# A change to a kernel

A Trainium2 kernel in raw Bass. Each change is traced through the code before it is run; then its result is given, and at the end why.

## The inputs

From the reference program:

~~~python
kernel_name = 'mk_xattn_seq_d1_seqx_r4_8f152c'
~~~

The reference program's inputs, by name, type and shape:

~~~text
x: float32 [8, 512, 256]
ctx_1024: float32 [8, 512, 256]
L0_xattn_scorer_logits: float32 [1, 512]
L0_xattn_ln1_g: float32 [256]
L0_xattn_ln1_b: float32 [256]
L0_xattn_c_attn_w: float32 [256, 768]
L0_xattn_c_attn_b: float32 [768]
L0_xattn_attn_proj_w: float32 [256, 256]
L0_xattn_attn_proj_b: float32 [256]
L0_xattn_lnx_g: float32 [256]
L0_xattn_lnx_b: float32 [256]
L0_xattn_q_attn_w: float32 [256, 256]
L0_xattn_q_attn_b: float32 [256]
L0_xattn_x_kv_w: float32 [256, 512]
L0_xattn_x_kv_b: float32 [512]
L0_xattn_x_proj_w: float32 [256, 256]
L0_xattn_x_proj_b: float32 [256]
L0_xattn_ln2_g: float32 [256]
L0_xattn_ln2_b: float32 [256]
L0_xattn_fc_w: float32 [256, 1024]
L0_xattn_fc_b: float32 [1024]
L0_xattn_mlp_proj_w: float32 [1024, 256]
L0_xattn_mlp_proj_b: float32 [256]
~~~

## The kernel

This version passes the check below. Parts that the changes do not touch are left out, as marked.

~~~python
from contextlib import ExitStack
import numpy as np
import concourse.bass as bass
from concourse import mybir
F32 = mybir.dt.float32
BF16 = mybir.dt.bfloat16
ACT = mybir.ActivationFunctionType
ALU = mybir.AluOpType
AX = mybir.AxisListType
P = 128
NB, T, H = 8, 512, 256
NH = 16
HD = H // NH
INNER = 4 * H
EPS = 1e-5
SCALE = HD ** -0.5
TB = T // P
HC = H // P
FC = INNER // P
GH = 4
NG = NH // GH
HP = NH // HC
VW = HD + 1
VROW = NH * VW + (32 - VW)
NEG = -3.0e38
STACK = 6 * HD
LAST = {"self": 0, "cross": 2}
KMAX = {"self": STACK, "cross": STACK + 3}
KALL = {kind: KMAX[kind] + 2 for kind in KMAX}
PARTS = {"q": (0, 1, 0, 1, 2, 0), "k": (0, 0, 1, 1, 0, 2)}
PAIRS = FC // 2
GELU_CUBIC = 0.044715
TP = 2
COLS = {}
for _name, _n in (("ln1_g", HC), ("ln1_b", HC), ("lnx_g", HC), ("lnx_b", HC), ("ln2_g", HC),
                  ("ln2_b", HC), ("q1", HC), ("k1", HC), ("q2", HC), ("k2", HC), ("fc_b", FC)):
    COLS[_name] = (sum(n for _, n in COLS.values()), _n)
NCOL = sum(n for _, n in COLS.values())
ROWS = ("v1", "proj1", "v2", "proj2", "mlp")
TILES = 3
GT = GH * TILES
BEATS = NG * GT
LEAD = GT + 6
PV_AT, ON_AT, MT_AFTER = {4: (0, 1), 7: (2, 3)}, 10, 2
BEAT = ("M", "S", "PV", "MT", "ON", "plan")
MAX_BANKS, EXP_BANKS = 3, 2
PLAN = {
# ... lines 48 to 55 left out
UNUSUAL = {
# ... lines 57 to 77 left out
EMPTY = (("Y", 0), ("X", NB))
OFFSET = {"L1": 1, "t1": 1, "q1": 1, "k1": 1, "v1": 1, "dq1": 1, "dk1": 1,
# ... lines 80 to 82 left out
FIRST, END = -1, NB + 2
# ... lines 84 to 96 left out
def other(name):
    return name[0] + ("2" if name[1] == "1" else "1")
class Attn:
    def __init__(self, kind, like, i):
        off = 0 if kind == "self" else -1
        self.kind, self.like, self.b = kind, like + off, i + off
        if kind == "self":
            self.n = 0 if self.like == 0 else 2 * self.b - 1
        else:
            self.n = 2 * NB - 1 if self.like == NB - 1 else 2 * self.b + 2
def attention_of(slot, like, i):
    if slot == "X":
        return Attn("self", like, i) if 0 <= like < NB else None
    return Attn("cross", like, i) if 1 <= like <= NB else None
def beside(slot, like, i, way):
    step = way if slot == ("X" if way < 0 else "Y") else 0
    there = ("Y" if slot == "X" else "X", like + step, i + step)
    return beside(*there, way) if there[:2] in EMPTY else there
# ... lines 115 to 117 left out
        def fixed(name, position, part=None):
            at, tile = around[1 + position // BEATS], position % BEATS
            if at is not None:
                yield name, tile if part is None else part, at.like, at.b, at, tile // GT
# ... lines 122 to 136 left out
def is_dense(name):
    return name not in ("M", "S", "PV", "R1", "R2", "R3", "L1", "u", "G", "y", "ma", "dR", "dq1", "dk1", "dq2", "dk2")
# ... lines 139 to 146 left out
    def __init__(self, like):
        self.like, self.within = like, {}
    def after(self, name, part):
        for key in (name, f"{name}.{part}"):
            self.within[key] = self.within.get(key, 0) + 1
    def __call__(self, name):
        return STARTED[self.like].get(name, 0) + self.within.get(name, 0)
def ordered(like, i):
    seen = Seen(like)
    for item in items(like, i):
        yield item, seen
        seen.after(item[0], item[1])
MAX_TILES = ((3,), (2,), (1, 0))
EXP_TILES = ((0,), (1,), (2, 3))
def widths(kind):
    return [min(T, P * (q + 1) + LAST[kind]) for q in range(TB)]
def block_kernel(nc, x, ctx, logits, w_qkv, w_proj1, w_q2, w_kv2, w_proj2, w_fc, w_mlp, cols, rows, out):
    with ExitStack() as stack:
        def sb(name, shape, dt=F32):
            return stack.enter_context(nc.sbuf_tensor(name, shape, dt))
        def sem(name):
            return stack.enter_context(nc.semaphore(name))
        max_scores = stack.enter_context(nc.psum_tensor("max_scores", [P, MAX_BANKS, T], F32))
        scores = stack.enter_context(nc.psum_tensor("scores", [P, EXP_BANKS, T], F32))
        pv_out = stack.enter_context(nc.psum_tensor("pv_out", [P, T], F32))
        dense = stack.enter_context(nc.psum_tensor("dense", [P, 2, T], F32))
        qkv_w = sb("qkv_w", [P, HC, 3 * H])
        proj1_w = sb("proj1_w", [P, HC, H])
        q2_w = sb("q2_w", [P, HC, H])
        kv2_w = sb("kv2_w", [P, HC, 2 * H])
        proj2_w = sb("proj2_w", [P, HC, H])
        fc_w = sb("fc_w", [P, HC, INNER])
        mlp_w = sb("mlp_w", [P, FC, H])
        col = sb("col", [P, NCOL])
        row = sb("row", [P, len(ROWS), H])
        ident = sb("ident", [P, P])
        ident_b = sb("ident_b", [P, P], BF16)
        mask = {"self": sb("mask_self", [P, P], BF16), "cross": sb("mask_cross", [P, P + 2], BF16)}
        minus_half = sb("minus_half", [P, TB])
        x_in = sb("x_in", [P, TB, H])
        hidden1 = sb("hidden1", [P, TB, H])
        hold = sb("hold", [P, TB, H])
        hidden2 = sb("hidden2", [P, TB, H])
        normed = sb("normed", [P, TB, H])
        attn_out = sb("attn_out", [P, TB, H])
        feat_a = sb("feat_a", [P, HC, T])
        feat_b = sb("feat_b", [P, HC, T])
        inner = sb("inner", [P, FC, T])
        key_bias = inner[0:1, 0, :]
        key_rest = inner[0:1, 1:3, :]
        key_parts = inner[0:1, 3:5, :].bitcast(BF16).rearrange("p a (b t) -> p (a b) t", t=T)
        signs_both = inner[0:3, 5, :].bitcast(BF16)
        signs = {"minus": signs_both[:, 0:T], "plus": signs_both[:, T:2 * T]}
        parts = {s: sb(f"parts_{s}", [P, 3, HC, T], BF16) for s in "qk"}
        rest = {s: sb(f"rest_{s}", [P, HC, T]) for s in "qk"}
        gelu_temp = [normed[:].rearrange("p t h -> p (t h)").rearrange("p (c t) -> p c t", t=T), rest["q"][:], rest["k"][:]]
        gelu_temp.append(gelu_temp[0])
        q_stack = [[sb(f"q_stack_{k}{h}", [KALL["cross"], NH // 2, T], BF16) for h in range(2)] for k in range(2)]
        k_stack = [[sb(f"k_stack_{k}{h}", [KALL["cross"], NH // 2, T], BF16) for h in range(2)] for k in range(2)]
        v_ones = [sb(f"v_ones_{k}", [P, TB, VROW]) for k in range(2)]
        row_max = sb("row_max", [P, 2, GH * TB])
        max_parts = sb("max_parts", [P, P], BF16)
        max_rows = sb("max_rows", [2 * GH * TB, P], BF16)
        WMAX = sum(widths("cross"))
        probs = sb("probs", [P, 2 * GH, WMAX])
# ... lines 212 to 218 left out
        shift = sb("shift", [P, TB])
        qkv_loaded = sem("qkv_loaded")
        weights_loaded = sem("weights_loaded")
        params_loaded = sem("params_loaded")
        consts_pool = sem("consts_pool")
        consts_dve = sem("consts_dve")
        const_rows_loaded = sem("const_rows_loaded")
        cross_rows_loaded = sem("cross_rows_loaded")
        x_loaded = sem("x_loaded")
        ctx_loaded = sem("ctx_loaded")
        resid_loaded = sem("resid_loaded")
        out_stored = sem("out_stored")
        stack_loaded = {n: [sem(f"{n}_stacked_{half}") for half in range(2)] for n in ("q1", "k1", "q2", "k2")}
# ... lines 232 to 246 left out
        hi = {n: sem(f"{n}_hi") for n in stack_loaded}
# ... lines 248 to 264 left out
        block = stack.enter_context(nc.Block())
        def wait(eng, sem_, value):
            if not (isinstance(value, int) and value <= 0):
                eng.wait_ge(sem_, value)
        def gate(eng, sem_, value):
            eng.wait_ge(sem_, value)
            eng.sem_inc(gates_passed, 1)
        def iterations(eng, body, after_first=None):
            for like in range(FIRST, END):
                body(like, like)
                if like == FIRST and after_first:
                    after_first()
# ... lines 277 to 287 left out
                return v_ready[name], b * 2 + part + 1
            if name in sum_ready:
                return sum_ready[name], b * 2 + part + 1
            if name == "f":
                return square_ready, b * FC + part + 1
            return out_ready, b * TB + part + 1
        def mask_of(kind, q):
            return mask[kind][:, 0:widths(kind)[q] - P * q]
        def prob_cols(kind):
            at, found = 0, []
            for k in range(TB):
                w = widths(kind)[TB - 1 - k]
                found.append((at, T - w, w))
                at += w
            return found
        @block.sync
        def _(sp):
            sp.dma_start(x_in[:], x[0].rearrange("(t p) h -> p t h", p=P)).then_inc(x_loaded, 16)
            sp.dma_start(col[:], cols).then_inc(params_loaded, 16)
            sp.dma_start(qkv_w[:], w_qkv.rearrange("(c p) n -> p c n", p=P)).then_inc(qkv_loaded, 16)
            sp.dma_start(row[:], rows.partition_broadcast(P)).then_inc(params_loaded, 16)
            sp.dma_start(key_bias[:], logits).then_inc(params_loaded, 16)
            for dst, src in ((proj1_w, w_proj1), (kv2_w, w_kv2), (q2_w, w_q2), (proj2_w, w_proj2),
                             (fc_w, w_fc), (mlp_w, w_mlp)):
                sp.dma_start(dst[:], src.rearrange("(c p) n -> p c n", p=P)).then_inc(weights_loaded, 16)
            sp.wait_ge(consts_pool, POOL_CONSTS)
            for turn_ in range(2):
                for half in range(2):
                    sp.dma_start(k_stack[turn_][half][KMAX["self"]:KALL["self"], :, :],
                                 signs["minus"][0:2, :].unsqueeze(1).to_broadcast([2, NH // 2, T])
                                 ).then_inc(const_rows_loaded, 16)
            def rows_for_cross(n):
                if n == 2:
                    sp.wait_ge(consts_dve, DVE_CONSTS)
                for half in range(2):
                    queries, keys = q_stack[n % 2][half], k_stack[n % 2][half]
                    if n == 2:
                        for dst, src in ((keys[KMAX["cross"]:KALL["cross"], :, :], signs["minus"][0:2, :]),
                                         (queries[STACK:KMAX["cross"], :, :], signs["plus"][:])):
                            sp.dma_start(dst, src.unsqueeze(1).to_broadcast([src.shape[0], NH // 2, T])
                                         ).then_inc(cross_rows_loaded, 16)
                        for r in range(3):
                            sp.dma_start(keys[STACK + r:STACK + r + 1, :, :],
                                         key_parts[0:1, r:r + 1, :].to_broadcast([1, NH // 2, T])).then_inc(cross_rows_loaded, 16)
                    elif n == 2 * NB - 1:
                        sp.dma_start(keys[STACK:KALL["cross"], :, :], k_stack[0][half][STACK:KALL["cross"], :, :]
                                     ).then_inc(cross_rows_loaded, 16)
                        sp.dma_start(queries[STACK:KMAX["cross"], :, :], q_stack[0][half][STACK:KMAX["cross"], :, :]
                                     ).then_inc(cross_rows_loaded, 16)
            def body(like, i):
                for (name, part, blike, b, at, g), seen in ordered(like, i):
                    if name == "dR":
                        wait(sp, resid_ready["R2"], seen("R2"))
                        sp.dma_start(hidden1[:], x[b].rearrange("(t p) h -> p t h", p=P)).then_inc(resid_loaded, 16)
                    if name == "tc" and part == HC - 1 and blike < NB - 1:
                        wait(sp, turned["tc"], (b + 1) * HC)
                        if blike + 2 < NB:
                            sp.dma_start(x_in[:], x[b + 2].rearrange("(t p) h -> p t h", p=P)).then_inc(x_loaded, 16)
                        else:
                            sp.dma_start(x_in[:], ctx[NB - 1].rearrange("(t p) h -> p t h", p=P)).then_inc(ctx_loaded, 16)
                    if name == "t1" and part == HC - 1:
                        wait(sp, turned["t1"], (b + 1) * HC)
                        if blike > 0:
                            sp.dma_start(x_in[:], ctx[b - 1].rearrange("(t p) h -> p t h", p=P)).then_inc(ctx_loaded, 16)
                        else:
                            sp.dma_start(x_in[:], x[1].rearrange("(t p) h -> p t h", p=P)).then_inc(x_loaded, 16)
                    if name in ("dq1", "dk1", "dq2", "dk2"):
                        name = name[1:]
                        kind = "self" if name[1] == "1" else "cross"
                        n = Attn(kind, blike + (kind == "cross"), b + (kind == "cross")).n
                        dst = (q_stack if name[0] == "q" else k_stack)[n % 2][part]
                        if kind == "cross":
                            sp.wait_ge(hi[name], (b + 1) * HC)
                        wait(sp, scores_made, (n - 1) * BEATS - (BEATS // 2 if part == 0 else 0))
                        if name == "k2" and part == 1:
                            rows_for_cross(n)
                        src = parts[name[0]]
                        for p_, ready in ((0, hi), (1, mid), (2, lo)):
                            if ready is not hi or kind == "self":
                                sp.wait_ge(ready[name], (b + 1) * HC)
                            for r, which in enumerate(PARTS[name[0]]):
                                if which == p_:
                                    sp.dma_start(dst[r * HD:(r + 1) * HD, :, :],
                                                 src[part * P // 2:(part + 1) * P // 2, p_].rearrange("p c t -> p (c t)")).then_inc(stack_loaded[name][part], 16)
                    if name == "MT":
                        sp.wait_ge(max_rows_ready, at.n * NG + g + 1)
                        sp.dma_start(q_stack[at.n % 2][g // 2][KMAX[at.kind]:KALL[at.kind], g % 2 * GH:(g % 2 + 1) * GH, :],
                                     max_rows[:]).then_inc(max_loaded, 16)
                    if name == "m":
                        sp.wait_ge(out_ready, b * TB + part + 1)
                        sp.dma_start(out[b, part * P:(part + 1) * P, :], hidden2[:, part, :]).then_inc(out_stored, 16)
            iterations(sp, body)
            sp.wait_ge(out_stored, NB * TB * 16)
        @block.tensor
        def _(pe):
            pe.wait_ge(consts_pool, POOL_CONSTS)
            pe.wait_ge(qkv_loaded, 16)
            def turn(dst, src, part, ready=None, before=0):
                for t in range(TB):
                    if ready and part == 0:
                        pe.wait_ge(ready, before + t + 1)
                    last = pe.transpose(dst[:, t * P:(t + 1) * P], src[:, t, part * P:(part + 1) * P], ident[:])
                return last
            def by_feature(dst, w, at, src):
                for c in range(HC):
                    last = pe.matmul(dst, w[:, c, at:at + P], src[:, c, :], start=(c == 0), stop=(c == HC - 1))
                return last
            def by_token(dst, src, w, at, t, some=range(HC), chunks=HC):
                for c in some:
                    last = pe.matmul(dst, src[:, c, t * P:(t + 1) * P], w[:, c, at:at + H],
                                     start=(c == 0), stop=(c == chunks - 1))
                return last
            def body(like, i):
                k = 0
                recent = [x_ for x_ in items(like - 1, i - 1) if is_dense(x_[0])] if like > FIRST else []
                def claim():
                    if len(recent) >= 2:
                        wait(pe, *released(recent[-2]))
                    return (BEFORE[like] + k) % 2
                for item in items(like, i):
                    name, part, blike, b, at, g = item
                    if name == "M":
                        head, r = part // TILES, part % TILES
                        if part in (0, BEATS // 2):
                            n = "1" if at.kind == "self" else "2"
                            for of in ("q" + n, "k" + n):
                                pe.wait_ge(stack_loaded[of][part // (BEATS // 2)], (at.b + 1) * 6 * 16)
                        if part == 0:
                            if at.kind == "self" and at.like == 0:
                                pe.wait_ge(const_rows_loaded, 4 * 16)
                                pe.wait_ge(consts_dve, 1)
                            if at.n in (2, 2 * NB - 1):
                                pe.wait_ge(cross_rows_loaded, (10 if at.n == 2 else 14) * 16)
                        half, head = head // (NH // 2), head % (NH // 2)
                        queries, keys = q_stack[at.n % 2][half], k_stack[at.n % 2][half]
                        rows_ = KMAX[at.kind]
                        W = widths(at.kind)
                        bank = part % MAX_BANKS
                        wait(pe, max_scores_read, at.n * BEATS + part + 1 - MAX_BANKS)
                        c0 = 0
                        for q in MAX_TILES[r]:
                            pe.matmul(max_scores[:, bank, c0:c0 + W[q]],
                                      queries[0:rows_, head, q * P:(q + 1) * P],
                                      keys[0:rows_, head, 0:W[q]], start=True, stop=False)
                            last = pe.matmul(max_scores[:, bank, c0 + q * P:c0 + W[q]], ident_b[:],
                                             mask_of(at.kind, q), start=False, stop=True)
                            c0 += W[q]
                        last.then_inc(max_scores_made, 1)
                    elif name == "S":
                        head, r = part // TILES, part % TILES
                        if part % GT == 0:
                            pe.wait_ge(max_loaded, (at.n * NG + g + 1) * 16)
                        rows_ = KALL[at.kind]
                        half, head = head // (NH // 2), head % (NH // 2)
                        queries, keys = q_stack[at.n % 2][half], k_stack[at.n % 2][half]
                        wait(pe, exp_done, at.n * BEATS + part + 1 - EXP_BANKS)
                        c0 = 0
                        for kb in EXP_TILES[r]:
                            _, q0, w = prob_cols(at.kind)[kb]
                            last = pe.matmul(scores[:, part % EXP_BANKS, c0:c0 + w],
                                             keys[0:rows_, head, kb * P:(kb + 1) * P],
                                             queries[0:rows_, head, q0:T], start=True, stop=True)
                            c0 += w
                        last.then_inc(scores_made, 1)
                    elif name == "PV":
                        pe.wait_ge(masked, at.n * NH * 2 + (g + 1) * GH * 2 - (TB - 1 - part))
                        if part == 0:
                            if g == 0:
# ... lines 456 to 518 left out
                if like == FIRST:
                    pe.wait_ge(weights_loaded, 6 * 16)
            iterations(pe, body)
        @block.scalar
        def _(act):
            act.wait_ge(consts_pool, POOL_CONSTS)
            nc.scalar.activation(o_turn[:, 0:TB], minus_half[:], ACT.Exp)
            act.wait_ge(params_loaded, 3 * 16)
            def column(name, part):
                at = COLS[name][0] + part
                return col[:, at:at + 1]
            def body(like, i):
                made = BEFORE[like]
                for (name, part, blike, b, at, g), seen in ordered(like, i):
                    if is_dense(name):
                        made = made + 1
                        d = dense[:, (BEFORE[like] + is_first[0]) % 2, :]
                        is_first[0] += 1
                    if name == "S":
                        head, r = part // TILES, part % TILES
                        if part % GT == 0:
                            wait(act, pv_done, at.n * NG + g - 1)
                        cols_ = prob_cols(at.kind)
                        c0, w = cols_[EXP_TILES[r][0]][0], sum(cols_[kb][2] for kb in EXP_TILES[r])
                        act.wait_ge(scores_made, at.n * BEATS + part + 1)
                        nc.scalar.activation(probs[:, head % (2 * GH), c0:c0 + w], scores[:, part % EXP_BANKS, 0:w],
                                             ACT.Exp, scale=SCALE).then_inc(exp_done, 1)
                    elif name == "PV" and part == TB - 1:
                        act.wait_ge(pv_done, at.n * NG + g + 1)
                        nc.scalar.copy(o_turn[:], pv_out[:]).then_inc(o_copied, 1)
                    elif name in ("t1", "tx", "t2"):
                        ln = {"t1": "ln1", "tx": "lnx", "t2": "ln2"}[name]
                        act.wait_ge(dense_made, made)
                        nc.scalar.activation((feat_a if name == "t1" else feat_b)[:, part, :], d, ACT.Identity,
                                             bias=column(ln + "_b", part), scale=column(ln + "_g", part)
                                             ).then_inc(turned[name], 1)
                    elif name in ("tc", "ta1", "ta2"):
                        act.wait_ge(dense_made, made)
                        nc.scalar.copy((feat_a if name == "tc" else feat_b)[:, part, :], d).then_inc(turned[name], 1)
                    elif name in hi:
                        if part == 0:
                            for n in "12":
                                for half in range(2):
                                    wait(act, stack_loaded[name[0] + n][half], seen(f"d{name[0]}{n}.{half}") * 96)
                        act.wait_ge(dense_made, made)
                        nc.scalar.activation(parts[name[0]][:, 0, part, :], d, ACT.Identity,
                                             bias=column(name, part)).then_inc(hi[name], 1)
                    elif name == "f":
                        act.wait_ge(dense_made, made)
                        nc.scalar.activation(inner[:, part, :], d, ACT.Identity,
                                             bias=column("fc_b", part)).then_inc(inner_ready, 1)
                        pair = part // 2
                        if part % 2 == 0:
                            wait(act, gelu_ready, b * PAIRS + (pair == 3))
                            if pair in (1, 2):
                                for n in "12":
                                    wait(act, lo["qk"[pair - 1] + n], seen("qk"[pair - 1] + n))
                        nc.scalar.activation(gelu_temp[pair][:, part % 2, :], d, ACT.Square,
                                             bias=column("fc_b", part)).then_inc(square_ready, 1)
                    elif name == "G":
                        act.wait_ge(cubic_ready, b * FC + 2 * part + 2)
                        nc.scalar.activation(gelu_temp[part], gelu_temp[part], ACT.Tanh,
                                             scale=GELU_CUBIC * (2 / np.pi) ** 0.5).then_inc(tanh_ready, 1)
            is_first = [0]
            def counted(like, i):
                is_first[0] = 0
                body(like, i)
            iterations(act, counted)
        @block.vector
        def _(dve):
            for turn_ in range(2):
                nc.vector.memset(v_ones[turn_][:], 1.0)
            nc.vector.memset(max_parts[:], 0.0)
            dve.wait_ge(consts_pool, POOL_CONSTS)
            nc.vector.tensor_copy(ident_b[:], ident[:]).then_inc(consts_dve, 1)
            def split_key_bias():
                dve.wait_ge(params_loaded, 3 * 16)
# ... lines 596 to 607 left out
            def column(name, part):
                at = COLS[name][0] + part
                return col[:, at:at + 1]
            def bias_row(name):
                return row[:, ROWS.index(name), :]
            def statistics(name, src, b, seen):
                wait(dve, norm_step["t1"], seen("L1") * 4)
                wait(dve, norm_step["tx"], seen("p1.1") * 4)
                wait(dve, norm_step["t2"], seen("p2.1") * 4)
                for t in range(TB):
                    last = nc.vector.bn_stats(stats[:, t, :], src[:, t, :])
                last.then_inc(stats_ready[name], 1)
                gate(dve, stats_ready[name], b + 1)
                for t in range(TB):
                    last = nc.vector.bn_aggr(mean_var[:, t, :], stats[:, t, :])
                last.then_inc(aggr_ready[name], 1)
            def body(like, i):
                made, k = BEFORE[like], 0
                for (name, part, blike, b, at, g), seen in ordered(like, i):
# ... lines 627 to 633 left out
                    elif name == "M":
                        j, r = part // TILES % GH, part % TILES
                        W = widths(at.kind)
# ... lines 637 to 652 left out
                    elif name == "MT":
                        dve.wait_ge(dense_made, made)
                        wait(dve, max_loaded, (at.n * NG + g) * 16)
                        nc.vector.tensor_copy(max_rows[:], d.bitcast(BF16)[0:2 * GH * TB, 0:P]).then_inc(max_rows_ready, 1)
                    elif name == "ON":
                        o = d.rearrange("p (q h e) -> p q h e", q=TB, h=GH)
# ... lines 659 to 665 left out
                    elif name in hi:
                        n = b * HC + part + 1
                        wait(dve, lo[name], b * HC)
                        wait(dve, lo[other(name)], seen(other(name)))
                        dve.wait_ge(hi[name], n)
                        nc.vector.scalar_tensor_tensor(out=rest[name[0]][:, part, :], in0=d, scalar=column(name, part),
                                                       in1=parts[name[0]][:, 0, part, :], op0=ALU.add,
# ... lines 673 to 685 left out
                    elif name in sum_ready:
                        h = hidden1 if name == "p1" else hidden2
                        dve.wait_ge(dense_made, made)
                        if part == 0:
                            dve.wait_ge(resid_ready["R1" if name == "p1" else "R2"], b + 1)
                            if name == "p2":
                                wait(dve, out_stored, seen("m") * 16)
                        hv, rv = (v[:, 2 * part:2 * part + 2, :].rearrange("p t h -> p (t h)")
                                  for v in (h, hidden1 if name == "p1" else hold))
# ... lines 695 to 714 left out
                        nc.vector.scalar_tensor_tensor(out=v, in0=gelu_temp[part], scalar=1.0, in1=v,
                                                       op0=ALU.add, op1=ALU.mult).then_inc(gelu_ready, 1)
            iterations(dve, body, split_key_bias)
        @block.gpsimd
        def _(pool):
            nc.gpsimd.memset(ident[:], 0.0).then_inc(consts_pool, 1)
            for kind in mask:
                nc.gpsimd.memset(mask[kind][:], 0.0).then_inc(consts_pool, 1)
            nc.gpsimd.memset(minus_half[:], -0.5).then_inc(consts_pool, 1)
            nc.gpsimd.memset(signs["minus"][:], -1.0).then_inc(consts_pool, 1)
            nc.gpsimd.memset(signs["plus"][:], 1.0).then_inc(consts_pool, 1)
            pool.wait_ge(consts_pool, 6)
            nc.gpsimd.affine_select(out=ident[:], in_=ident[:], compare_op=ALU.not_equal, fill=1.0, base=0,
                                    pattern=[[-1, P]], channel_multiplier=1).then_inc(consts_pool, 1)
            for kind in mask:
                nc.gpsimd.affine_select(out=mask[kind][:], in_=mask[kind][:], compare_op=ALU.is_ge, fill=NEG,
                                        base=LAST[kind], pattern=[[-1, P + LAST[kind]]],
                                        channel_multiplier=1).then_inc(consts_pool, 1)
            pool.wait_ge(consts_pool, POOL_CONSTS)
            def add_row(dst, src, name):
                return nc.gpsimd.tensor_tensor(dst, src, row[:, ROWS.index(name):ROWS.index(name) + 1, :]
                                               .to_broadcast([P, TB, H]), ALU.add)
            def normalise(name, dst, src, b):
                gate(pool, aggr_ready[name], b + 1)
                nc.gpsimd.tensor_scalar(var_eps[:], mean_var[:, :, 1], EPS, None, ALU.add).then_inc(norm_step[name], 1)
                pool.wait_ge(norm_step[name], b * 4 + 1)
                nc.gpsimd.tensor_tensor(rstd[:], var_eps[:], minus_half[:], ALU.pow).then_inc(norm_step[name], 1)
                pool.wait_ge(norm_step[name], b * 4 + 2)
                nc.gpsimd.tensor_tensor(mean_rstd[:], mean_var[:, :, 0], rstd[:], ALU.mult).then_inc(norm_step[name], 1)
                gate(pool, norm_step[name], b * 4 + 3)
                nc.gpsimd.tensor_scalar(shift[:], mean_rstd[:], -1.0, None, ALU.mult).then_inc(norm_step[name], 1)
                gate(pool, norm_step[name], b * 4 + 4)
                for t in range(TB):
                    nc.gpsimd.tensor_scalar(dst[:, t, :], src[:, t, :], rstd[:, t:t + 1], shift[:, t:t + 1],
                                            ALU.mult, ALU.add).then_inc(norm_ready[name], 1)
            def body(like, i):
                for (name, part, blike, b, at, g), seen in ordered(like, i):
                    if name == "R2":
                        pool.wait_ge(sum_ready["p1"], (b + 1) * TP)
                        wait(pool, sum_ready["p2"], seen("p2"))
                        add_row(hold[:], hidden1[:], "proj2").then_inc(resid_ready["R2"], 1)
                    elif name == "R1":
                        if blike == 0:
                            pool.wait_ge(params_loaded, 3 * 16)
                        pool.wait_ge(resid_loaded, (b + 1) * 16)
                        add_row(hidden1[:], hidden1[:], "proj1").then_inc(resid_ready["R1"], 1)
                    elif name == "L1":
                        normalise("t1", x_in, x_in, b)
                    elif name == "p1" and part == 1:
                        wait(pool, gelu_ready, seen("y"))
                        wait(pool, turned["t2"], seen("t2"))
                        normalise("tx", normed, hidden1, b)
                    elif name == "p2" and part == 1:
                        wait(pool, turned["tx"], seen("tx"))
                        normalise("t2", normed, hidden2, b)
                    elif name == "R3":
                        pool.wait_ge(norm_ready["t2"], (b + 1) * TB)
                        add_row(hidden2[:], hidden2[:], "mlp").then_inc(resid_ready["R3"], 1)
                    elif name in lo:
                        pool.wait_ge(mid[name], b * HC + part + 1)
                        nc.gpsimd.tensor_tensor(parts[name[0]][:, 2, part, :], rest[name[0]][:, part, :],
                                                parts[name[0]][:, 1, part, :], ALU.subtract).then_inc(lo[name], 1)
                    elif name == "S" and part % (2 * TILES) >= TILES:
                        gate(pool, exp_done, at.n * BEATS + part + 1)
                        s0 = (part // TILES - 1) % (2 * GH)
                        for kb in EXP_TILES[part % TILES]:
                            c0, q0, _ = prob_cols(at.kind)[kb]
                            v = probs[:, s0:s0 + 2, c0:c0 + P]
                            nc.gpsimd.affine_select(out=v, in_=v, compare_op=ALU.is_ge, fill=0.0,
                                                    base=q0 - kb * P + LAST[at.kind], pattern=[[0, 2], [1, P]],
                                                    channel_multiplier=-1).then_inc(masked, 1)
            iterations(pool, body)
DVE_CONSTS = 7
POOL_CONSTS = 9
def kernel(x, ctx_1024, L0_xattn_scorer_logits, L0_xattn_ln1_g, L0_xattn_ln1_b, L0_xattn_c_attn_w,
           L0_xattn_c_attn_b, L0_xattn_attn_proj_w, L0_xattn_attn_proj_b, L0_xattn_lnx_g, L0_xattn_lnx_b,
           L0_xattn_q_attn_w, L0_xattn_q_attn_b, L0_xattn_x_kv_w, L0_xattn_x_kv_b, L0_xattn_x_proj_w,
           L0_xattn_x_proj_b, L0_xattn_ln2_g, L0_xattn_ln2_b, L0_xattn_fc_w, L0_xattn_fc_b,
           L0_xattn_mlp_proj_w, L0_xattn_mlp_proj_b):
    import concourse.bacc as bacc
    from concourse.bass_utils import run_bass_kernel_spmd
    def split_order(w):
        lead = w.shape[:-1]
        w = w.reshape(*lead, 2, HP // 2, HC, HD)
        return np.moveaxis(w, (-4, -3, -2, -1), (-3, -1, -4, -2)).reshape(*lead, H)
    def by_partition(v):
        return np.reshape(v, (-1, P)).T
    qkv, qkv_b = np.asarray(L0_xattn_c_attn_w), np.asarray(L0_xattn_c_attn_b)
    kv, kv_b = np.asarray(L0_xattn_x_kv_w), np.asarray(L0_xattn_x_kv_b)
    q2, q2_b = np.asarray(L0_xattn_q_attn_w), np.asarray(L0_xattn_q_attn_b)
    columns = {"ln1_g": L0_xattn_ln1_g, "ln1_b": L0_xattn_ln1_b, "lnx_g": L0_xattn_lnx_g,
               "lnx_b": L0_xattn_lnx_b, "ln2_g": L0_xattn_ln2_g, "ln2_b": L0_xattn_ln2_b,
               "q1": split_order(qkv_b[:H]), "k1": split_order(qkv_b[H:2 * H]), "q2": split_order(q2_b),
               "k2": split_order(kv_b[:H]), "fc_b": L0_xattn_fc_b}
    arrays = {
        "in_x": x, "in_ctx": ctx_1024, "in_logits": L0_xattn_scorer_logits,
        "in_w_qkv": np.concatenate([split_order(qkv[:, :H]), split_order(qkv[:, H:2 * H]), qkv[:, 2 * H:]], 1),
        "in_w_proj1": L0_xattn_attn_proj_w,
        "in_w_q2": split_order(q2),
        "in_w_kv2": np.concatenate([split_order(kv[:, :H]), kv[:, H:]], 1),
        "in_w_proj2": L0_xattn_x_proj_w, "in_w_fc": L0_xattn_fc_w, "in_w_mlp": L0_xattn_mlp_proj_w,
        "in_cols": np.concatenate([by_partition(np.asarray(columns[n])) for n in COLS], 1),
        "in_rows": np.stack([qkv_b[2 * H:], np.asarray(L0_xattn_attn_proj_b), kv_b[H:],
                             np.asarray(L0_xattn_x_proj_b), np.asarray(L0_xattn_mlp_proj_b)]),
    }
    arrays = {n: np.ascontiguousarray(a) for n, a in arrays.items()}
    nc = bacc.Bacc("TRN2", target_bir_lowering=False, num_devices=1, dynamic_dma_scratch_size=1024)
    args = [nc.dram_tensor(n, a.shape, mybir.dt.from_np(a.dtype), kind="ExternalInput").ap()
            for n, a in arrays.items()]
    args.append(nc.dram_tensor("out_y", (NB, T, H), F32, kind="ExternalOutput").ap())
    block_kernel(nc, *args)
    return run_bass_kernel_spmd(nc, [arrays], core_ids=[0]).results[0]["out_y"]
~~~

## The check

Each version is built for the chip and then run in the instruction-level simulator with its race detector on. The run must end, and the outputs must be finite and agree with the reference within bounds. A version can fail by a data race, a semaphore race, a deadlock, NaN or inf, wrong values, a read of memory that it has not written, or a refusal by the build. The simulator fills memory that was never written with NaN and refuses most reads of bytes that still belong to an earlier tile.

## Change 1, to the kernel above

~~~diff
--- before.py
+++ after.py
@@ -22,11 +22,16 @@
 HP = NH // HC
 VW = HD + 1
 VROW = NH * VW + (32 - VW)
-NEG = -3.0e38
 STACK = 6 * HD
 LAST = {"self": 0, "cross": 2}
-KMAX = {"self": STACK, "cross": STACK + 3}
-KALL = {kind: KMAX[kind] + 2 for kind in KMAX}
+KMAX = STACK + 3
+KALL = KMAX + 2
+STEP = 5
+STEPS = -(-(P - 1) // STEP)
+KSTEP = KALL + STEPS
+STEP_Q = [2.0 ** (50 - 25 * i) for i in range(STEP)]
+STEP_K = [-2.0 ** (25 * j - 52) for j in range(1, STEP + 1)]
+LOADS = {"q": 7, "k": 6}
 PARTS = {"q": (0, 1, 0, 1, 2, 0), "k": (0, 0, 1, 1, 0, 2)}
 PAIRS = FC // 2
 GELU_CUBIC = 0.044715
@@ -181,7 +186,7 @@
         row = sb("row", [P, len(ROWS), H])
         ident = sb("ident", [P, P])
         ident_b = sb("ident_b", [P, P], BF16)
-        mask = {"self": sb("mask_self", [P, P], BF16), "cross": sb("mask_cross", [P, P + 2], BF16)}
+        no_max = sb("no_max", [2, P], BF16)
         minus_half = sb("minus_half", [P, TB])
         x_in = sb("x_in", [P, TB, H])
         hidden1 = sb("hidden1", [P, TB, H])
@@ -195,14 +200,17 @@
         key_bias = inner[0:1, 0, :]
         key_rest = inner[0:1, 1:3, :]
         key_parts = inner[0:1, 3:5, :].bitcast(BF16).rearrange("p a (b t) -> p (a b) t", t=T)
+        step_q = inner[0:STEPS, 6, :].bitcast(BF16)[:, 0:T]
+        no_bias = inner[0:3, 6, :].bitcast(BF16)[:, T:2 * T]
+        step_k = inner[0:STEPS, 7, :].bitcast(BF16)[:, 0:LAST["cross"] + T]
         signs_both = inner[0:3, 5, :].bitcast(BF16)
         signs = {"minus": signs_both[:, 0:T], "plus": signs_both[:, T:2 * T]}
         parts = {s: sb(f"parts_{s}", [P, 3, HC, T], BF16) for s in "qk"}
         rest = {s: sb(f"rest_{s}", [P, HC, T]) for s in "qk"}
         gelu_temp = [normed[:].rearrange("p t h -> p (t h)").rearrange("p (c t) -> p c t", t=T), rest["q"][:], rest["k"][:]]
         gelu_temp.append(gelu_temp[0])
-        q_stack = [[sb(f"q_stack_{k}{h}", [KALL["cross"], NH // 2, T], BF16) for h in range(2)] for k in range(2)]
-        k_stack = [[sb(f"k_stack_{k}{h}", [KALL["cross"], NH // 2, T], BF16) for h in range(2)] for k in range(2)]
+        q_stack = [[sb(f"q_stack_{k}{h}", [KSTEP, NH // 2, T], BF16) for h in range(2)] for k in range(2)]
+        k_stack = [[sb(f"k_stack_{k}{h}", [KSTEP, NH // 2, T], BF16) for h in range(2)] for k in range(2)]
         v_ones = [sb(f"v_ones_{k}", [P, TB, VROW]) for k in range(2)]
         row_max = sb("row_max", [P, 2, GH * TB])
         max_parts = sb("max_parts", [P, P], BF16)
@@ -222,7 +230,7 @@
         params_loaded = sem("params_loaded")
         consts_pool = sem("consts_pool")
         consts_dve = sem("consts_dve")
-        const_rows_loaded = sem("const_rows_loaded")
+        const_rows_loaded = [sem(f"const_rows_loaded_{turn_}") for turn_ in range(2)]
         cross_rows_loaded = sem("cross_rows_loaded")
         x_loaded = sem("x_loaded")
         ctx_loaded = sem("ctx_loaded")
@@ -291,8 +299,8 @@
             if name == "f":
                 return square_ready, b * FC + part + 1
             return out_ready, b * TB + part + 1
-        def mask_of(kind, q):
-            return mask[kind][:, 0:widths(kind)[q] - P * q]
+        def mask_from(kind, q):
+            return 0 if q == 0 else P * q + LAST[kind]
         def prob_cols(kind):
             at, found = 0, []
             for k in range(TB):
@@ -307,33 +315,35 @@
             sp.dma_start(qkv_w[:], w_qkv.rearrange("(c p) n -> p c n", p=P)).then_inc(qkv_loaded, 16)
             sp.dma_start(row[:], rows.partition_broadcast(P)).then_inc(params_loaded, 16)
             sp.dma_start(key_bias[:], logits).then_inc(params_loaded, 16)
-            for dst, src in ((proj1_w, w_proj1), (kv2_w, w_kv2), (q2_w, w_q2), (proj2_w, w_proj2),
-                             (fc_w, w_fc), (mlp_w, w_mlp)):
-                sp.dma_start(dst[:], src.rearrange("(c p) n -> p c n", p=P)).then_inc(weights_loaded, 16)
-            sp.wait_ge(consts_pool, POOL_CONSTS)
-            for turn_ in range(2):
+            def load(*weights):
+                for dst, src in weights:
+                    sp.dma_start(dst[:], src.rearrange("(c p) n -> p c n", p=P)).then_inc(weights_loaded, 16)
+            load((proj1_w, w_proj1), (kv2_w, w_kv2), (q2_w, w_q2))
+            def constant_rows(turn_):
                 for half in range(2):
-                    sp.dma_start(k_stack[turn_][half][KMAX["self"]:KALL["self"], :, :],
-                                 signs["minus"][0:2, :].unsqueeze(1).to_broadcast([2, NH // 2, T])
-                                 ).then_inc(const_rows_loaded, 16)
+                    queries, keys = q_stack[turn_][half], k_stack[turn_][half]
+                    for dst, src in ((queries[STACK:KMAX, :, :], signs["plus"][:]), (keys[STACK:KMAX, :, :], no_bias),
+                                     (keys[KMAX:KALL, :, :], signs["minus"][0:2, :]),
+                                     (queries[KALL:KSTEP, :, :], step_q),
+                                     (keys[KALL:KSTEP, :, :], step_k[:, LAST["cross"]:LAST["cross"] + T])):
+                        sp.dma_start(dst, src.unsqueeze(1).to_broadcast([src.shape[0], NH // 2, T])
+                                     ).then_inc(const_rows_loaded[turn_], 16)
             def rows_for_cross(n):
                 if n == 2:
                     sp.wait_ge(consts_dve, DVE_CONSTS)
                 for half in range(2):
-                    queries, keys = q_stack[n % 2][half], k_stack[n % 2][half]
+                    keys = k_stack[n % 2][half]
                     if n == 2:
-                        for dst, src in ((keys[KMAX["cross"]:KALL["cross"], :, :], signs["minus"][0:2, :]),
-                                         (queries[STACK:KMAX["cross"], :, :], signs["plus"][:])):
-                            sp.dma_start(dst, src.unsqueeze(1).to_broadcast([src.shape[0], NH // 2, T])
-                                         ).then_inc(cross_rows_loaded, 16)
                         for r in range(3):
                             sp.dma_start(keys[STACK + r:STACK + r + 1, :, :],
                                          key_parts[0:1, r:r + 1, :].to_broadcast([1, NH // 2, T])).then_inc(cross_rows_loaded, 16)
+                        sp.dma_start(keys[KALL:KSTEP, :, :], step_k[:, 0:T].unsqueeze(1).to_broadcast([STEPS, NH // 2, T])
+                                     ).then_inc(cross_rows_loaded, 16)
                     elif n == 2 * NB - 1:
-                        sp.dma_start(keys[STACK:KALL["cross"], :, :], k_stack[0][half][STACK:KALL["cross"], :, :]
+                        sp.dma_start(keys[STACK:KSTEP, :, :], k_stack[0][half][STACK:KSTEP, :, :]
                                      ).then_inc(cross_rows_loaded, 16)
-                        sp.dma_start(queries[STACK:KMAX["cross"], :, :], q_stack[0][half][STACK:KMAX["cross"], :, :]
-                                     ).then_inc(cross_rows_loaded, 16)
+            sp.wait_ge(consts_pool, POOL_CONSTS)
+            constant_rows(0)
             def body(like, i):
                 for (name, part, blike, b, at, g), seen in ordered(like, i):
                     if name == "dR":
@@ -362,6 +372,10 @@
                         if name == "k2" and part == 1:
                             rows_for_cross(n)
                         src = parts[name[0]]
+                        if name[0] == "q":
+                            sp.dma_start(dst[KMAX:KALL, :, :].rearrange("r h (t p) -> r (h t) p", p=P),
+                                         no_max[:].unsqueeze(1).to_broadcast([2, NH // 2 * TB, P])
+                                         ).then_inc(stack_loaded[name][part], 16)
                         for p_, ready in ((0, hi), (1, mid), (2, lo)):
                             if ready is not hi or kind == "self":
                                 sp.wait_ge(ready[name], (b + 1) * HC)
@@ -369,9 +383,12 @@
                                 if which == p_:
                                     sp.dma_start(dst[r * HD:(r + 1) * HD, :, :],
                                                  src[part * P // 2:(part + 1) * P // 2, p_].rearrange("p c t -> p (c t)")).then_inc(stack_loaded[name][part], 16)
+                        if n == 0 and name == "k1" and part == 1:
+                            constant_rows(1)
+                            load((proj2_w, w_proj2), (fc_w, w_fc), (mlp_w, w_mlp))
                     if name == "MT":
                         sp.wait_ge(max_rows_ready, at.n * NG + g + 1)
-                        sp.dma_start(q_stack[at.n % 2][g // 2][KMAX[at.kind]:KALL[at.kind], g % 2 * GH:(g % 2 + 1) * GH, :],
+                        sp.dma_start(q_stack[at.n % 2][g // 2][KMAX:KALL, g % 2 * GH:(g % 2 + 1) * GH, :],
                                      max_rows[:]).then_inc(max_loaded, 16)
                     if name == "m":
                         sp.wait_ge(out_ready, b * TB + part + 1)
@@ -411,33 +428,35 @@
                         if part in (0, BEATS // 2):
                             n = "1" if at.kind == "self" else "2"
                             for of in ("q" + n, "k" + n):
-                                pe.wait_ge(stack_loaded[of][part // (BEATS // 2)], (at.b + 1) * 6 * 16)
+                                pe.wait_ge(stack_loaded[of][part // (BEATS // 2)], (at.b + 1) * LOADS[of[0]] * 16)
                         if part == 0:
-                            if at.kind == "self" and at.like == 0:
-                                pe.wait_ge(const_rows_loaded, 4 * 16)
+                            if at.n < 2:
+                                pe.wait_ge(const_rows_loaded[at.n], 10 * 16)
+                            if at.n == 0:
                                 pe.wait_ge(consts_dve, 1)
                             if at.n in (2, 2 * NB - 1):
-                                pe.wait_ge(cross_rows_loaded, (10 if at.n == 2 else 14) * 16)
+                                pe.wait_ge(cross_rows_loaded, (8 if at.n == 2 else 10) * 16)
                         half, head = head // (NH // 2), head % (NH // 2)
                         queries, keys = q_stack[at.n % 2][half], k_stack[at.n % 2][half]
-                        rows_ = KMAX[at.kind]
                         W = widths(at.kind)
                         bank = part % MAX_BANKS
                         wait(pe, max_scores_read, at.n * BEATS + part + 1 - MAX_BANKS)
                         c0 = 0
                         for q in MAX_TILES[r]:
-                            pe.matmul(max_scores[:, bank, c0:c0 + W[q]],
-                                      queries[0:rows_, head, q * P:(q + 1) * P],
-                                      keys[0:rows_, head, 0:W[q]], start=True, stop=False)
-                            last = pe.matmul(max_scores[:, bank, c0 + q * P:c0 + W[q]], ident_b[:],
-                                             mask_of(at.kind, q), start=False, stop=True)
+                            m0 = mask_from(at.kind, q)
+                            if m0 > 0:
+                                pe.matmul(max_scores[:, bank, c0:c0 + m0],
+                                          queries[0:KMAX, head, q * P:(q + 1) * P],
+                                          keys[0:KMAX, head, 0:m0], start=True, stop=True)
+                            last = pe.matmul(max_scores[:, bank, c0 + m0:c0 + W[q]],
+                                             queries[0:KSTEP, head, q * P:(q + 1) * P],
+                                             keys[0:KSTEP, head, m0:W[q]], start=True, stop=True)
                             c0 += W[q]
                         last.then_inc(max_scores_made, 1)
                     elif name == "S":
                         head, r = part // TILES, part % TILES
                         if part % GT == 0:
                             pe.wait_ge(max_loaded, (at.n * NG + g + 1) * 16)
-                        rows_ = KALL[at.kind]
                         half, head = head // (NH // 2), head % (NH // 2)
                         queries, keys = q_stack[at.n % 2][half], k_stack[at.n % 2][half]
                         wait(pe, exp_done, at.n * BEATS + part + 1 - EXP_BANKS)
@@ -445,8 +464,8 @@
                         for kb in EXP_TILES[r]:
                             _, q0, w = prob_cols(at.kind)[kb]
                             last = pe.matmul(scores[:, part % EXP_BANKS, c0:c0 + w],
-                                             keys[0:rows_, head, kb * P:(kb + 1) * P],
-                                             queries[0:rows_, head, q0:T], start=True, stop=True)
+                                             keys[0:KALL, head, kb * P:(kb + 1) * P],
+                                             queries[0:KALL, head, q0:T], start=True, stop=True)
                             c0 += w
                         last.then_inc(scores_made, 1)
                     elif name == "PV":
@@ -559,7 +578,7 @@
                         if part == 0:
                             for n in "12":
                                 for half in range(2):
-                                    wait(act, stack_loaded[name[0] + n][half], seen(f"d{name[0]}{n}.{half}") * 96)
+                                    wait(act, stack_loaded[name[0] + n][half], seen(f"d{name[0]}{n}.{half}") * LOADS[name[0]] * 16)
                         act.wait_ge(dense_made, made)
                         nc.scalar.activation(parts[name[0]][:, 0, part, :], d, ACT.Identity,
                                              bias=column(name, part)).then_inc(hi[name], 1)
@@ -718,18 +737,25 @@
         @block.gpsimd
         def _(pool):
             nc.gpsimd.memset(ident[:], 0.0).then_inc(consts_pool, 1)
-            for kind in mask:
-                nc.gpsimd.memset(mask[kind][:], 0.0).then_inc(consts_pool, 1)
+            for zero in (no_max[:], no_bias, step_q, step_k):
+                nc.gpsimd.memset(zero, 0.0).then_inc(consts_pool, 1)
             nc.gpsimd.memset(minus_half[:], -0.5).then_inc(consts_pool, 1)
             nc.gpsimd.memset(signs["minus"][:], -1.0).then_inc(consts_pool, 1)
             nc.gpsimd.memset(signs["plus"][:], 1.0).then_inc(consts_pool, 1)
-            pool.wait_ge(consts_pool, 6)
+            pool.wait_ge(consts_pool, 8)
             nc.gpsimd.affine_select(out=ident[:], in_=ident[:], compare_op=ALU.not_equal, fill=1.0, base=0,
                                     pattern=[[-1, P]], channel_multiplier=1).then_inc(consts_pool, 1)
-            for kind in mask:
-                nc.gpsimd.affine_select(out=mask[kind][:], in_=mask[kind][:], compare_op=ALU.is_ge, fill=NEG,
-                                        base=LAST[kind], pattern=[[-1, P + LAST[kind]]],
-                                        channel_multiplier=1).then_inc(consts_pool, 1)
+            for n, fill in enumerate(STEP_Q):
+                v = step_q.rearrange("p (t q) -> p t q", q=P)
+                pool.wait_ge(consts_pool, 9 + n)
+                nc.gpsimd.affine_select(out=v, in_=v, compare_op=ALU.not_equal, fill=fill, base=-n,
+                                        pattern=[[0, TB], [1, P]], channel_multiplier=-STEP).then_inc(consts_pool, 1)
+            for n, fill in enumerate([STEP_K[-1]] + STEP_K[:-1]):
+                v = step_k[:, LAST["cross"]:].rearrange("p (t k) -> p t k", k=P)
+                pool.wait_ge(consts_pool, 9 + STEP + n)
+                compare, base, way = (ALU.is_ge, STEP - 1, 1) if n == 0 else (ALU.not_equal, -n, -1)
+                nc.gpsimd.affine_select(out=v, in_=v, compare_op=compare, fill=fill, base=base,
+                                        pattern=[[0, TB], [-way, P]], channel_multiplier=way * STEP).then_inc(consts_pool, 1)
             pool.wait_ge(consts_pool, POOL_CONSTS)
             def add_row(dst, src, name):
                 return nc.gpsimd.tensor_tensor(dst, src, row[:, ROWS.index(name):ROWS.index(name) + 1, :]
@@ -785,7 +811,7 @@
                                                     channel_multiplier=-1).then_inc(masked, 1)
             iterations(pool, body)
 DVE_CONSTS = 7
-POOL_CONSTS = 9
+POOL_CONSTS = 9 + 2 * STEP
 def kernel(x, ctx_1024, L0_xattn_scorer_logits, L0_xattn_ln1_g, L0_xattn_ln1_b, L0_xattn_c_attn_w,
            L0_xattn_c_attn_b, L0_xattn_attn_proj_w, L0_xattn_attn_proj_b, L0_xattn_lnx_g, L0_xattn_lnx_b,
            L0_xattn_q_attn_w, L0_xattn_q_attn_b, L0_xattn_x_kv_w, L0_xattn_x_kv_b, L0_xattn_x_proj_w,
~~~

### Trace

1. Hunks in order.
- Constants: `NEG` goes; `KMAX` = 99 and `KALL` = 101 become plain numbers; `STEP` = 5, `STEPS` = ceil(127/5) = 26, `KSTEP` = 127; `STEP_Q`, `STEP_K`, `LOADS`.
- SBUF: both `mask` tiles go, `no_max` [2,128] is new; `step_q`, `no_bias`, `step_k` alias `inner` chunks 6 and 7; the stacks grow to 127 partitions.
- `const_rows_loaded` becomes two semaphores; `mask_of` becomes `mask_from`.
- SP: `load` is split in two, plus `constant_rows(turn_)` and a changed `rows_for_cross`; a `no_max` DMA precedes each q load; `constant_rows(1)` and three weight loads follow the first dk1.1; the MT destination is renamed.
- PE: waits use `LOADS`; M uses separate matmuls without the mask matmul; S uses `KALL`.
- ACT: the stack wait is rescaled. Pool: new constants, `POOL_CONSTS` = 19.

2. Pool constants. The memsets are ident, four zeros, minus_half and two signs, which is 8, matching `wait_ge(consts_pool, 8)`. The ident select makes 9. Five step_q selects wait 9..13 and end at 14; five step_k selects wait 14..18 and end at 19. Each select waits for the previous write, so the GPSIMD cores' lack of ordering is covered. `9 + 2 * STEP` is 19. Closed.

3. Does the pattern mask the right keys? For step_q the expression is `-n - 5p + q`; equality fills q = 5p+n with 2^(50-25n). For step_k, n = 0 keeps `4 + 5p - k >= 0` and fills k > 5p+4 with -2^73; n = 1..4 fills k = 5p+n with -2^(25n-52). Each query q = 5p+i lies in one row. Its product with k = 5p+j is -2^(25(j-i)-2). At j = i+1 that is -2^23; the most negative is 2^50 times -2^73 = -2^123, finite in fp32. All factors are powers of two, exact in bf16. Query 127 is 5*25+2, row 25, the last.

4. Question: is an allowed key disturbed? At j = i and i at least 1, -0.25 is added; at j = i-1, -2^-27. These products enter only M, whose result is the row maximum. S reads rows `0:KALL`, without step rows. A maximum low by at most 0.25 scales numerator and denominator alike after the exponential with SCALE 0.25, and cancels. No value fault.

5. Column offsets. Self: keys take `step_k[:, 2:514]`, repeating every 128; block q uses `m0` = 128q to 128(q+1) for q > 0, so relative keys are 0..127. Cross: keys take `step_k[:, 0:T]`, so key 128q+2+d reads relative column d. At q = 3, m0 = 386 and W = 512 give d = 0..125. At q = 0, m0 = 0 and columns 0 and 1 are zeros from the memset, so W = 130 is covered. Bank sums for cross are 512, 386 and 130+258 = 388, within 512 fp32.

6. PSUM flags. Each M matmul is `start=True, stop=True` on disjoint columns. The Trainium skill's page "PSUM — Partial Sum Buffer" states that a first_mm clears bits over the whole bank, not data. No later matmul accumulates into these columns, so nothing is lost. The bank is reused only after the `max_scores_read` wait.

7. M now also reads rows 99..100, the maximum rows. Could they hold an old maximum or NaN? The q load first writes `no_max` zeros there, counted in `stack_loaded`. PE waits `(at.b + 1) * LOADS[of[0]] * 16`, 112 for b = 0 on q, 96 on k: one no_max plus six parts, and six. For half 1 the wait is at part 24. MT later writes only heads of its own group, after that group's M was reduced (the lines between are partly left out; max_rows come from it). Later M reads other heads. Closed.

8. Does `no_max` overwrite rows still read by S of n-2? Before it stands `wait(sp, scores_made, (n - 1) * BEATS - (BEATS // 2 if part == 0 else 0))`. For n = 2, part 0: 24, half 0's S of n = 0 done; part 1: 48, all done. S also waited `max_loaded`, which orders the earlier MT DMA. The ordering rests on semaphores, as the Trainium skill's page "DMA: Bandwidth & Descriptors" requires.

9. Rows 96..98 for self. `constant_rows` puts ones in queries and zeros in keys, both turns, both halves: ten DMAs per turn. PE waits `const_rows_loaded[at.n]`, 160, at n = 0 and n = 1. Self n is 0,1,3..13; cross n is 2,4..14,15. At n = 2 the keys get 3 bias rows and one step block per half, 8 DMAs, wait 128. At n = 15 two copies raise it to 160. The n = 15 copy takes rows 96..126 from turn 0; queries' ones on turn 1 are already there. `rows_for_cross` runs at part 1, after all S of n-2. Closed.

10. `inner` aliasing: could f overwrite chunks 6 or 7 before SP's DMAs read them? The step reads end by `const_rows_loaded[1]` at M n = 1 and `cross_rows_loaded` at M n = 2, and f of b = 0 depends on the attention n = 2 through the residual chain. Full schedule is left out, but the data dependence holds. The first writes are ordered by SP's `consts_pool` wait.

11. Could the delayed weights hang PE? PE waits 6*16 at the end of like -1. The last three loads follow dk1.1 of n = 0; `OFFSET` has dk1 at 1, so it is in like -1. Its own waits are hi, mid, lo of k1, also offset 1, and `scores_made` at -48, skipped. All producers run before PE's end-of-body wait. No cycle is visible.

12. Legality: 127 partitions from base 0, bf16 both sides; no_max's `(h t) p` merges strides 512 and 128; shapes [2,32,128] agree. SBUF use falls: 516 bytes leave, 256 come. ACT's wait uses 7 or 6 times 16, consistent with step 7.

13. No fault follows. The riskiest new access is M's read of rows 99..100, closed by the `LOADS`-based `stack_loaded` wait. The forecast is a pass, with remaining doubt in the unseen schedule and left-out DVE lines.

Verdict before the run: it passes the check (chance of passing: 87 in 100).

### Result

The version failed with a semaphore race.

~~~text
SemaphoreRace: SP (I-126) increments semaphore 112:q1_stacked_0 from 112 to 128 and is not ordered after Activation (I-9247)'s wait for it >= 112, which can be met by SP (I-73) (incremented it to 16), SP (I-75) (incremented it to 32), SP (I-76) (incremented it to 48), SP (I-77) (incremented it to 64), SP (I-79) (incremented it to 80), SP (I-80) (incremented it to 96), SP (I-82) (incremented it to 112) and also by SP (I-75) (incremented it to 32), SP (I-76) (incremented it to 48), SP (I-77) (incremented it to 64), SP (I-79) (incremented it to 80), SP (I-80) (incremented it to 96), SP (I-82) (incremented it to 112) and this update: on hardware the wait may pass after either.
~~~

## Trying a fix

Activation (I-9247) waits for q1_stacked_0 >= 112, the seven loads of the first dq1.0: the `no_max` load and six parts. SP (I-126) is the eighth increment, to 128: the `no_max` load of dq1.0 for b = 1. There n = 1, so the `scores_made` target is -24 and skipped. For self, `hi` is awaited only in the loop below that load. The six part loads follow it, and `hi` follows ACT's stack wait, so they are ordered; the added `sp.dma_start` with `no_max` is ordered neither after that wait nor after the increments it counted. The repair must put the `hi` wait before `no_max`. Cross, half 0 and 1, already has it there; dropping the `kind` condition gives self the same order and leaves the loads in place.

~~~diff
--- before.py
+++ after.py
@@ -367,6 +367,5 @@
                         n = Attn(kind, blike + (kind == "cross"), b + (kind == "cross")).n
                         dst = (q_stack if name[0] == "q" else k_stack)[n % 2][part]
-                        if kind == "cross":
-                            sp.wait_ge(hi[name], (b + 1) * HC)
+                        sp.wait_ge(hi[name], (b + 1) * HC)
                         wait(sp, scores_made, (n - 1) * BEATS - (BEATS // 2 if part == 0 else 0))
                         if name == "k2" and part == 1:
@@ -378,5 +377,5 @@
                                          ).then_inc(stack_loaded[name][part], 16)
                         for p_, ready in ((0, hi), (1, mid), (2, lo)):
-                            if ready is not hi or kind == "self":
+                            if ready is not hi:
                                 sp.wait_ge(ready[name], (b + 1) * HC)
                             for r, which in enumerate(PARTS[name[0]]):
~~~

With `hi` awaited first, every increment of a q or k stack semaphore follows ACT's stack wait for the previous loads, and through it the increments that this wait and PE's wait counted. No new cycle is visible: SP already needed `hi` before its first part load, and nothing is issued between the two places. Counts stay at 7 and 6. The remaining risk is a second fault, hidden by the early stop, in the step rows or in left-out lines. Chance of passing: 88 in 100.

The patched version passed the check.

The run confirms that the self `no_max` increments are now ordered; the patched version was not run on a chip. It cures the fault, giving up only the chance to issue that load before `hi` in self. The two hunks were not tested apart. The forecast's "nothing is issued between the two places" is false: in the failing version the `no_max` load stood between them for q, and that was the fault. The "must" in "The repair must put the `hi` wait before `no_max`" is too strong: an SP wait before `no_max` for the previous total of that stack semaphore would also place the increment after the counted ones; that was not run.

## Why change 1 failed

Where a wait counts DMA increments, as here, an increment that it did not count is safe only if ordered after the wait or after the increments it counted. Before the change, `hi` gave self loads that order. The Trainium skill's "DMA: Bandwidth & Descriptors" says an HWDGE load on k engines posts 16 − k at once. With outer dim 2, `no_max` posts 14 early, so ACT could overwrite `parts` still being read: wrong values are possible on a chip; none was run.

The trace in hindsight. Step 8's answer holds, but its question was too narrow. It asked of `no_max` only whether it overwrites rows still read, and it traced n = 2, a cross load, where `sp.wait_ge(hi[name], (b + 1) * HC)` stands first. The first repeated self load is n = 1, where `scores_made` gives a target of -24 for part 0 and 0 for part 1, both skipped.

Step 12 then passed ACT's wait as "consistent with step 7", a check of totals alone. It assumed that a matching total can be met by the intended increments only. Step 7's "Closed" and step 13's riskiest access rest on the same count, which the early increment could help to fill, so neither was settled, and step 13's "No fault follows" was false. The arithmetic 7 × 16 was right, and the patched version keeps it.

To carry over. When a DMA is added to a group that shares one counting semaphore, check on every repeat of the group, in each branch that may skip a guard, that its increment is ordered after each consumer's wait for the previous total or after the increments which that wait counted.
